# A change to a kernel

A Trainium2 kernel in Tile. Each change is traced through the code before it is run; then its result is given, and at the end why.

## The inputs

From the reference program:

~~~python
kernel_name = 'mk_adaln_d2_jaxref_r4_a226e6'
~~~

The reference program's inputs, by name, type and shape:

~~~text
L0_attn_x: float32 [8, 1024, 256]
L0_attn_W_query: float32 [256, 256]
L0_attn_W_key: float32 [256, 256]
L0_attn_W_value: float32 [256, 256]
L0_attn_W_proj: float32 [256, 256]
L0_attn_b_proj: float32 [256]
L0_ffn_W_r: float32 [256, 256]
L0_ffn_W_k: float32 [256, 256]
L0_ffn_W_v: float32 [256, 256]
L0_ffn_mu_r: float32 [256]
L0_ffn_mu_k: float32 [256]
L0_c: float32 [8, 256]
L0_wmod: float32 [256, 1536]
L1_attn_Wq: float32 [256, 256]
L1_attn_Wk: float32 [256, 256]
L1_attn_Wv: float32 [256, 256]
L1_attn_Wo: float32 [256, 256]
L1_ffn_W: float32 [256, 256]
L1_ffn_b: float32 [256]
L1_ffn_lora_down: float32 [4, 100]
L1_ffn_lora_up: float32 [50, 4]
L1_ffn_down_aux: float32 [100, 256]
L1_ffn_up_aux: float32 [256, 50]
L1_c: float32 [8, 256]
L1_wmod: float32 [256, 1536]
~~~

## The kernel

This version passes the check below.

~~~python
from contextlib import ExitStack
import numpy as np
import concourse.bass as bass
import concourse.tile as tile
from concourse import mybir
from concourse._compat import with_exitstack
from concourse.masks import make_identity
F32 = mybir.dt.float32
F32R = mybir.dt.float32r
BF16 = mybir.dt.bfloat16
AF = mybir.ActivationFunctionType
ALU = mybir.AluOpType
B, T, D, H, DH = 8, 1024, 256, 16, 16
P = 128
NB = T // P
NBIG = -3.0e38
VW = 17
GW = 4752.0
HB, YB, PTB, LAG, PAB, SMB, STB = 4, 6, 3, 1, 2, 3, 2
NQ, NK = 4, 6
S1, S2, AD = 1, 1, 1
XB = 3
NPRE, NPOST = 11, (19, 12)
DBG = True
LEAD, PINM, PINS = 0.8, False, True
PRE = (0.9, 2.9), (2.6, 4.0)
PRE_FIRST = 0.5
POST = (1.6, 3.6), (4.2, 5.9)
@with_exitstack
def kernel_body(
    ctx: ExitStack,
    tc: tile.TileContext,
    x_in,
    wq0, wk0, wv0, wp0, bp0,
    wr0, wkf0, wvf0, mur0, muk0,
    ct0, wmod0,
    wq1, wk1, wv1, wo1,
    wf1, bf1, ldT, luT, daux, uauxT,
    ct1, wmod1,
    rows, rope,
    out,
    units=None,
):
    nc = tc.nc
    PE, ACT, DVE, POOL, SP = nc.tensor, nc.scalar, nc.vector, nc.gpsimd, nc.sync
    cp = ctx.enter_context(tc.tile_pool(name="cp", bufs=1))
    wp = ctx.enter_context(tc.tile_pool(name="wp", bufs=2))
    sp = ctx.enter_context(tc.tile_pool(name="sp", bufs=2))
    ps = ctx.enter_context(tc.tile_pool(name="ps", bufs=1, space=bass.MemoryType.PSUM))
    dp = ctx.enter_context(tc.tile_pool(name="dp", bufs=1, space=bass.MemoryType.DRAM))
    def pa(name):
        return ps.tile([P, 512], F32, tag="pa", name=name, bufs=PAB)
    def small(name):
        return sp.tile([P, D], F32, tag="small", name=name, bufs=2)
    ident = cp.tile([P, P], F32, tag="ident", name="ident")
    make_identity(nc, ident)
    mask = cp.tile([P, 512], BF16, tag="mask", name="mask")
    POOL.memset(mask, 0.0)
    POOL.affine_select(mask[:, 512 - P :], mask[:, 512 - P :], [[-1, P]], ALU.is_ge, NBIG,
                       base=0, channel_multiplier=1)
    pw = cp.tile([P, 4], F32, tag="pw", name="pw")
    POOL.memset(pw, -0.5)
    NROW = 64
    scr = {(l, i, n): dp.tile([4, 2, NROW, 2, T], F32R, tag=f"scr{n}{l}{i}", name=f"scr{n}{l}{i}")
           for l in range(2) for i in range(2) for n in "qk"}
    def init_rows(l, i, c):
        tok = slice(c * 512, (c + 1) * 512)
        for n in "qk":
            POOL.dma_start(scr[l, i, n][:, :, 0:16, :, tok], rows[l, "qk".index(n), ..., tok])
    qt = [cp.tile([P, 2, 2, 512], F32R, tag=f"qt{i}", name=f"qt{i}") for i in range(NQ)]
    kh = [cp.tile([P, 2, 512], F32R, tag=f"kh{i}", name=f"kh{i}") for i in range(NK)]
    vt = [cp.tile([P, NB, 288], F32, tag=f"vt{i}", name=f"vt{i}") for i in range(2)]
    def init_q(i, eng):
        for e in range(2):
            eng.memset(qt[i][64 * (1 - e) : 64 * (2 - e), e].bitcast(F32), 0.0)
    def init_v(i):
        POOL.memset(vt[i][:, :, H * VW :], 0.0)
        POOL.memset(vt[i][:, :, 0 : H * VW].rearrange("p j (h w) -> p j h w", w=VW)[:, :, :, 16:17], 1.0)
    x1 = [dp.tile([T, D], F32, tag=f"x1_{b}", name=f"x1_{b}") for b in range(B)]
    modT, gates, silu = {}, {}, {}
    def mod_start(l, ct):
        c = cp.tile([P, 2, B], F32, tag=f"mod_c{l}", name=f"mod_c{l}")
        SP.dma_start(c, ct.rearrange("(k p) b -> p k b", p=P))
        e = cp.tile([P, 2, B], F32, tag=f"mod_e{l}", name=f"mod_e{l}")
        ACT.activation(e, c, AF.Exp, scale=-1.0)
        DVE.tensor_scalar(e, e, 1.0, None, ALU.add)
        DVE.reciprocal(e, e)
        DVE.tensor_tensor(c, c, e, ALU.mult)
        silu[l] = c
        modT[l] = cp.tile([P, 4, 2, B], F32, tag=f"modT{l}", name=f"modT{l}")
        gates[l] = dp.tile([B, 2, D], F32, tag=f"gates{l}", name=f"gates{l}")
    def mod_part(l, wmod, ch):
        s, m = silu[l], modT[l]
        w = sp.tile([P, 2, D], F32, tag="wst", name=f"wmod{l}_{ch}")
        SP.dma_start(w, wmod.rearrange("(k p) n -> p k n", p=P)[:, :, ch * D : (ch + 1) * D])
        p = pa(f"pmod{l}_{ch}")
        fslot = {0: 0, 1: 1, 3: 2, 4: 3}
        if ch in fslot:
            for f in range(2):
                for k in range(2):
                    PE.matmul(p[:, f * B : (f + 1) * B], w[:, k, f * P : (f + 1) * P], s[:, k, :],
                              start=(k == 0), stop=(k == 1))
            DVE.tensor_scalar(m[:, fslot[ch], :, :], p[:, 0 : 2 * B].rearrange("p (f b) -> p f b", f=2),
                              1.0 if ch in (1, 4) else 0.0, None, ALU.add)
        else:
            for k in range(2):
                PE.matmul(p[:B, :D], s[:, k, :], w[:, k, :], start=(k == 0), stop=(k == 1))
            g = small(f"gate{l}_{ch}")[:B]
            DVE.tensor_copy(g, p[:B, :D])
            a = small(f"gabs{l}_{ch}")[:B]
            DVE.scalar_tensor_tensor(a, g, -1.0, g, ALU.mult, ALU.max)
            DVE.tensor_scalar(a, a, 0.25, None, ALU.max)
            DVE.tensor_scalar(g, g, 0.0, 2.0, ALU.is_ge, ALU.mult)
            DVE.scalar_tensor_tensor(g, g, 1.0, a, ALU.subtract, ALU.mult)
            SP.dma_start(gates[l][:, 0 if ch == 2 else 1, :], g)
    mu = cp.tile([P, 2, 2], F32, tag="mu", name="mu")
    SP.dma_start(mu[:, 0, :], mur0.rearrange("(k p) -> p k", p=P))
    SP.dma_start(mu[:, 1, :], muk0.rearrange("(k p) -> p k", p=P))
    def split(dst, src):
        DVE.tensor_copy(dst[:, 0], src)
        POOL.tensor_tensor(dst[:, 1], src, dst[:, 0].bitcast(F32), ALU.subtract)
    def weight(w, tag, name):
        raw = sp.tile([P, 2, D], F32, tag="wst", name=f"raw_{name}")
        SP.dma_start(raw, w.rearrange("(k p) n -> p k n", p=P))
        hl = wp.tile([P, 2, 2, D], F32R, tag=tag, name=f"w_{name}", bufs=1)
        split(hl, raw)
        return hl
    def gated(raw_src, g_bc, tag, name, scale=None):
        raw = sp.tile([P, 2, D], F32, tag="wst", name=f"rawg_{name}")
        SP.dma_start(raw, raw_src.rearrange("(k p) n -> p k n", p=P))
        wg = sp.tile([P, 2, D], F32, tag="wst", name=f"wg_{name}")
        gb = g_bc.unsqueeze(1).broadcast_to((P, 2, D))
        if scale is None:
            POOL.tensor_tensor(wg, raw, gb, ALU.mult)
        else:
            DVE.scalar_tensor_tensor(wg, raw, scale, gb, ALU.mult, ALU.mult)
        hl = wp.tile([P, 2, 2, D], F32R, tag=tag, name=f"wgs_{name}", bufs=1)
        split(hl, wg)
        return hl
    W = {}
    TERMS = ((0, 0), (0, 1), (1, 0))
    def layer_weights(l):
        if l == 0:
            W["q"], W["k"], W["v"] = (weight(w, t, f"{t}0") for w, t in ((wq0, "wq"), (wk0, "wk"), (wv0, "wv")))
        else:
            W["q"], W["k"], W["v"] = (weight(w, t, f"{t}1") for w, t in ((wq1, "wq"), (wk1, "wk"), (wv1, "wv")))
    def ffn_weights():
        W["r"], W["kf"] = weight(wr0, "wr", "r0"), weight(wkf0, "wkf", "kf0")
    wtot = dp.tile([D, D], F32, tag="wtot", name="wtot")
    def lora_weight():
        ld = small("ld")
        SP.dma_start(ld[:100, 0:4], ldT)
        da = small("da")
        SP.dma_start(da[:100, :], daux)
        p1 = pa("p_l1")
        PE.matmul(p1[:4, :D], ld[:100, 0:4], da[:100, :], start=True, stop=True)
        t1 = small("t1")
        DVE.tensor_copy(t1[:4, :], p1[:4, :D])
        lu = small("lu")
        SP.dma_start(lu[:4, 0:50], luT)
        p2 = pa("p_l2")
        PE.matmul(p2[:50, :D], lu[:4, 0:50], t1[:4, :], start=True, stop=True)
        t2 = small("t2")
        DVE.tensor_copy(t2[:50, :], p2[:50, :D])
        ua = small("ua")
        SP.dma_start(ua[:50, :], uauxT)
        wt = sp.tile([P, 2, D], F32, tag="wst", name="wt")
        SP.dma_start(wt, wf1.rearrange("(k p) n -> p k n", p=P))
        p3 = pa("p_l3")
        for k in range(2):
            PE.matmul(p3[:, k * D : (k + 1) * D], t2[:50, k * P : (k + 1) * P], ua[:50, :], start=True, stop=True)
        DVE.tensor_tensor(wt, wt, p3.rearrange("p (k n) -> p k n", k=2), ALU.add)
        SP.dma_start(wtot.rearrange("(k p) n -> p k n", p=P), wt)
    bias_bc = {}
    def bias_load(l, src):
        t = cp.tile([P, D], F32, tag=f"bias{l}", name=f"bias{l}")
        SP.dma_start(t, src.partition_broadcast(P))
        bias_bc[l] = t
    def layernorm_T(l, which, b, xt, name, ys):
        st = sp.tile([P, 4, 6], F32, tag="st", name=f"st_{name}")
        mv = sp.tile([P, 4, 2], F32, tag="mv", name=f"mv_{name}")
        for j in range(4):
            DVE.bn_stats(st[:, j, :], xt[:, j, :])
            DVE.bn_aggr(mv[:, j, :], st[:, j, :])
        yield
        rs = sp.tile([P, 4], F32, tag="rs", name=f"rs_{name}")
        DVE.tensor_scalar(rs, mv[:, :, 1], 1e-5, None, ALU.add)
        POOL.tensor_tensor(rs, rs, pw, ALU.pow)
        nb = sp.tile([P, 4], F32, tag="nb", name=f"nb_{name}")
        DVE.scalar_tensor_tensor(nb, mv[:, :, 0], -1.0, rs, ALU.mult, ALU.mult)
        xn = xt if which == 0 else sp.tile([P, 4, D], F32, tag="xn", name=f"xn_{name}", bufs=1)
        for j in range(4):
            ACT.activation(xn[:, j, :], xt[:, j, :], AF.Identity, scale=rs[:, j : j + 1], bias=nb[:, j : j + 1])
        yield S1
        for k in range(2):
            pt = pa(f"ptr_{name}_{k}")
            for j in range(4):
                PE.transpose(pt[:, j * P : (j + 1) * P], xn[:, j, k * P : (k + 1) * P], ident)
            ACT.activation(ys[k], pt, AF.Identity,
                           scale=modT[l][:, 2 * which + 1, k, b : b + 1],
                           bias=modT[l][:, 2 * which, k, b : b + 1])
            yield
    def split_T(ys, name):
        hl = []
        for k in range(2):
            h = sp.tile([P, 512], F32R, tag="h2", name=f"h_{name}_{k}", bufs=HB)
            DVE.tensor_copy(h, ys[k])
            lo = sp.tile([P, 512], F32R, tag="l2", name=f"l_{name}_{k}", bufs=HB)
            POOL.tensor_tensor(lo, ys[k], h.bitcast(F32), ALU.subtract)
            hl.append((h, lo))
        return hl
    def ytile(name):
        return sp.tile([P, 512], F32, tag="y2", name=name, bufs=YB)
    def proj_T(p, w, hl, m):
        n = 0
        for k in range(2):
            for wi, xi in TERMS:
                PE.matmul(p, w[:, wi, k, m * P : (m + 1) * P], hl[k][xi], start=(n == 0), stop=(n == 5))
                n += 1
    def proj_tok(p, w, hl, j):
        n = 0
        for k in range(2):
            for wi, xi in TERMS:
                PE.matmul(p, hl[k][xi][:, j * P : (j + 1) * P], w[:, wi, k, :], start=(n == 0), stop=(n == 5))
                n += 1
    def src_x(l, b):
        return x_in[b] if l == 0 else x1[b]
    def load_x(l, b, c, name):
        xt = sp.tile([P, 4, D], F32, tag="x", name=name, bufs=XB)
        SP.dma_start(xt, src_x(l, b)[c * 512 : (c + 1) * 512, :].rearrange("(j p) d -> p j d", p=P))
        return xt
    def pre(u, c):
        l, b = divmod(u, B)
        if b == 0 and c == 0 and u != first:
            layer_weights(l)
            yield
        V = vt[u % 2]
        if True:
            tok = slice(c * 512, (c + 1) * 512)
            xt = load_x(l, b, c, f"xa_{u}_{c}")
            ys = [ytile(f"ya_{u}_{c}_{k}") for k in range(2)]
            yield from layernorm_T(l, 0, b, xt, f"a_{u}_{c}", ys)
            hl = split_T(ys, f"a_{u}_{c}")
            yield S2
            if l == 1:
                cs = sp.tile([P, 2, 512], F32, tag="cs", name=f"cs_{u}_{c}", bufs=1)
                SP.dma_start(cs, rope[:, :, tok].rearrange("s p t -> p s t"))
            for m in range(2):
                for n in ("q", "k"):
                    p = pa(f"p{n}_{u}_{c}_{m}")
                    proj_T(p, W[n], hl, m)
                    h = sp.tile([P, 512], F32R, tag="h2", name=f"{n}h_{u}_{c}_{m}", bufs=HB)
                    lo = sp.tile([P, 512], F32R, tag="l2", name=f"{n}l_{u}_{c}_{m}", bufs=HB)
                    if l == 0:
                        raw = ytile(f"raw{n}_{u}_{c}_{m}")
                        ACT.copy(raw, p)
                        DVE.tensor_copy(h, raw)
                        POOL.tensor_tensor(lo, raw, h.bitcast(F32), ALU.subtract)
                    else:
                        sw = ytile(f"sw{n}_{u}_{c}_{m}")
                        DVE.stream_shuffle(sw, p, SWAP)
                        t1 = ytile(f"rt{n}_{u}_{c}_{m}")
                        DVE.tensor_tensor(t1, p, cs[:, 0, :], ALU.mult)
                        POOL.tensor_tensor(sw, sw, cs[:, 1, :], ALU.mult)
                        POOL.tensor_tensor(t1, t1, sw, ALU.add)
                        ACT.copy(h, t1)
                        POOL.tensor_tensor(lo, t1, h.bitcast(F32), ALU.subtract)
                    dst = scr[l, u % 2, n].rearrange("g e r m t -> (g e) r m t")
                    for t, part in enumerate((h, lo, h) if n == "q" else (h, h, lo)):
                        SP.dma_start(dst[:, 16 + 16 * t : 32 + 16 * t, m, tok].bitcast(F32), part.bitcast(F32))
                    yield
            for jj in range(2):
                p = pa(f"pv_{u}_{c}_{jj}")
                for j2 in range(2):
                    proj_tok(p[:, j2 * D : (j2 + 1) * D], W["v"], hl, 2 * jj + j2)
                j0 = 4 * c + 2 * jj
                ACT.copy(
                    V[:, j0 : j0 + 2, 0 : H * VW].rearrange("p j (h w) -> p j h w", w=VW)[:, :, :, 0:DH],
                    p.rearrange("p (j h w) -> p j h w", j=2, w=DH),
                )
                yield
    QK, NKH = {}, [0]
    OWN, DONE, MDONE = {}, [], []
    def rowmax(u, c, g):
        if len(QK) < NQ:
            init_q(len(QK), POOL)
        Q = qt[len(QK) % NQ]
        K = [kh[(NKH[0] + i) % NK] for i in range(c + 1)]
        NKH[0] += c + 1
        if DBG:
            for q in (Q, *K):
                if OWN.get(id(q)) not in (None, *DONE):
                    print("VIOL", (u, c, g), OWN[id(q)])
                OWN[id(q)] = u, c, g
        QK[u, c, g] = Q, K
        sq, sk = scr[u // B, u % 2, "q"], scr[u // B, u % 2, "k"]
        for e in range(2):
            SP.dma_start(Q[64 * e : 64 * e + 64, e].bitcast(F32), sq[g, e, :, :, c * 512 : (c + 1) * 512].bitcast(F32))
        for i in range(c + 1):
            SP.dma_start(K[i].bitcast(F32), sk[g].rearrange("e r p t -> (e r) p t")[:, :, i * 512 : (i + 1) * 512].bitcast(F32))
        yield 1
        mx = sp.tile([P, 2, 2, 4], F32, tag="mx", name=f"mx_{u}_{g}_{c}")
        if c == 1:
            ml = sp.tile([P, 2, 2, 4], F32, tag="mlo", name=f"mlo_{u}_{g}")
        for p in range(2):
            for i in range(4):
                for hf in range(c + 1):
                    w = 512 if hf < c else P * (i + 1)
                    sm = [ps.tile([P, 512], F32, tag="sm", name=f"sm_{u}_{g}_{p}_{c}_{i}_{hf}_{e}", bufs=SMB) for e in range(2)]
                    for e in range(2):
                        PE.matmul(sm[e][:, :w], Q[:, e, p, i * P : (i + 1) * P], K[hf][:, p, 0:w], start=True, stop=True)
                    for e in range(2):
                        if hf < c:
                            DVE.tensor_reduce(ml[:, e, p, i : i + 1], sm[e][:, :w], mybir.AxisListType.X, ALU.max)
                        else:
                            dump = sp.tile([P, 512], BF16, tag="dump", name=f"dump_{u}_{g}_{p}_{c}_{i}_{e}")
                            DVE.tensor_tensor_reduce(dump[:, :w], sm[e][:, :w], mask[:, 512 - w :], -1.0, 3.0e38,
                                                     ALU.add, ALU.min, mx[:, e, p, i : i + 1])
                yield 4 * c + i + 1
        if c == 1:
            DVE.scalar_tensor_tensor(mx, ml, -1.0, mx, ALU.mult, ALU.min)
        pt = pa(f"pmx_{u}_{g}_{c}")
        PE.transpose(pt[:16, :P], mx.rearrange("q e p i -> q (e p i)"), ident)
        mt = sp.tile([16, P], F32R, tag="mt", name=f"mt_{u}_{g}_{c}")
        DVE.tensor_copy(mt, pt[:16, :P])
        for e in range(2):
            SP.dma_start(Q[64 * e : 64 * e + 1, e].bitcast(F32), mt[8 * e : 8 * e + 8].bitcast(F32))
        MDONE.append((u, c, g))
        yield 1
    CTX, ANCHOR = {}, []
    def attend(u, c, g):
        assert (u, c, g) in MDONE
        Q, K = QK[u, c, g]
        V = vt[u % 2]
        if g == 0 and c == 0:
            CTX[u] = dp.tile([2, 4, P, 512], F32, tag="ctx", name=f"ctx_{u}", bufs=2)
        pend = []
        def flush(pv, c, j, off, pt):
            for i4 in (3, 2, 1, 0):
                h = 8 * (i4 % 2) + 2 * g + i4 // 2
                PE.matmul(pv[32 * i4 : 32 * i4 + 32, off:512], V[:, j, VW * h : VW * h + 32],
                          pt[:, i4, 0 : 512 - off], start=(j == 0), stop=(j == 4 * c + 3))
            if j == 4 * c + 3:
                cu = sp.tile([P, 512], F32, tag="cu", name=f"cu_{u}_{g}_{c}", bufs=2)
                ACT.copy(cu, pv)
                SP.dma_start(CTX[u][c, g], cu)
        if True:
            pv = ps.tile([P, 512], F32, tag="pv", name=f"pvo_{u}_{g}_{c}", bufs=1)
            for j in range(4 * c + 4):
                off = max(0, P * j - 512 * c)
                w = 512 - off
                pt = sp.tile([P, 4, 512], F32, tag="pt", name=f"pt_{u}_{g}_{c}_{j}", bufs=PTB)
                n = 2 if w <= 256 else 1
                for p0 in range(0, 2, n):
                    st = [ps.tile([P, 512], F32, tag="st" if STB else "pa", name=f"st_{u}_{g}_{c}_{j}_{p0}_{e}", bufs=STB or PAB) for e in range(2)]
                    for p in range(p0, p0 + n):
                        for e in range(2):
                            mm_ = PE.matmul(
                                st[e][:, (p - p0) * w : (p - p0 + 1) * w],
                                K[j // 4][64 * e : 64 * e + 64, p, (j % 4) * P : (j % 4 + 1) * P],
                                Q[64 * e : 64 * e + 64, e, p, off:512], start=True, stop=True)
                            ANCHOR.append(mm_)
                    for e in range(2):
                        ACT.activation(pt[:, 2 * e + p0 : 2 * e + p0 + n, :w],
                                       st[e][:, : n * w].rearrange("k (p q) -> k p q", p=n), AF.Exp, scale=0.25)
                if P * j >= 512 * c:
                    POOL.affine_select(pt[:, :, 0:P], pt[:, :, 0:P], [[0, 4], [1, P]], ALU.is_ge, 0.0,
                                       base=0, channel_multiplier=-1)
                pend.append((pv, c, j, off, pt))
                if len(pend) > LAG:
                    flush(*pend.pop(0))
                yield max(w, 200) / GW
        for args in pend:
            flush(*args)
    CARRY, WG = {}, {}
    def post(u, c):
        l, b = divmod(u, B)
        rdr = dp.tile([16, 512], F32, tag="rdr", name=f"rdr_{u}_{c}", bufs=3)
        rec = sp.tile([64, P], F32, tag="rec", name=f"rec_{u}_{c}")
        SP.dma_start(rec, CTX[u][c].rearrange("g (i r) (a f) -> (g i) r a f", r=32, f=P)[:, 16])
        DVE.reciprocal(rec, rec)
        SP.dma_start(rdr.rearrange("h (a f) -> (h a) f", f=P), rec)
        if c == 0:
            g_bc = sp.tile([P, 2, D], F32, tag="gbc", name=f"gbc_{u}", bufs=1)
            SP.dma_start(g_bc, gates[l][b].partition_broadcast(P))
            if l == 0:
                wo = gated(wp0, g_bc[:, 0], "wo", f"p_{u}")
                wf = gated(wvf0, g_bc[:, 1], "wf", f"v_{u}", scale=0.5)
            else:
                wo = gated(wo1, g_bc[:, 0], "wo", f"o_{u}")
                wf = gated(wtot, g_bc[:, 1], "wf", f"f_{u}")
            bb = sp.tile([P, D], F32, tag="bb", name=f"bb_{u}")
            POOL.tensor_tensor(bb, bias_bc[l], g_bc[:, l], ALU.mult)
            WG[u] = wo, wf, bb
        wo, wf, bb = WG[u]
        yield
        if True:
            ctx_n = []
            for p in range(2):
                cx = ytile(f"cx_{u}_{c}_{p}")
                SP.dma_start(cx, CTX[u][c].rearrange("g (e p r) t -> p (g e) r t", p=2, r=32)[p, :, 0:DH])
                rb = ytile(f"rb_{u}_{c}_{p}")
                SP.dma_start(rb, rdr.rearrange("(g e p) t -> p (g e) t", g=4, e=2)[p]
                             .rearrange("h (o t) -> h o t", o=1).broadcast_to((8, DH, 512)))
                POOL.tensor_tensor(rb, cx, rb, ALU.mult)
                ctx_n.append(rb)
            yield
            hl = split_T(ctx_n, f"c_{u}_{c}")
            yield S2
            xt = load_x(l, b, c, f"xb_{u}_{c}")
            POOL.tensor_tensor(xt, xt, bb.unsqueeze(1).broadcast_to((P, 4, D)), ALU.add) if l == 0 else None
            for jj in range(2):
                p = pa(f"po_{u}_{c}_{jj}")
                for j2 in range(2):
                    proj_tok(p[:, j2 * D : (j2 + 1) * D], wo, hl, 2 * jj + j2)
                xs = xt[:, 2 * jj : 2 * jj + 2, :].rearrange("p j d -> p (j d)")
                DVE.tensor_tensor(xs, xs, p, ALU.add)
                yield
            ys = [ytile(f"yf_{u}_{c}_{k}") for k in range(2)]
            yield from layernorm_T(l, 1, b, xt, f"f_{u}_{c}", ys)
            if l == 0:
                new = sp.tile([P, 2, 1], F32, tag="carry", name=f"carry_{u}_{c}")
                for k in range(2):
                    ACT.copy(new[:, k, :], ys[k][:, 511:512])
                ds_ = []
                for k in range(2):
                    d = ytile(f"d_{u}_{c}_{k}")
                    DVE.tensor_tensor(d[:, 1:512], ys[k][:, 1:512], ys[k][:, 0:511], ALU.subtract)
                    if c == 0:
                        DVE.tensor_copy(d[:, 0:1], ys[k][:, 0:1])
                    else:
                        DVE.tensor_tensor(d[:, 0:1], ys[k][:, 0:1], CARRY[u][:, k, :], ALU.subtract)
                    ds_.append(d)
                CARRY[u] = new
                yield
                mixed = []
                for s_ in range(2):
                    mixed.append([])
                    for k in range(2):
                        h = sp.tile([P, 512], F32R, tag="h2", name=f"mh_{u}_{c}_{s_}_{k}", bufs=HB)
                        lo = sp.tile([P, 512], F32R, tag="l2", name=f"ml_{u}_{c}_{s_}_{k}", bufs=HB)
                        t = ds_[k] if s_ == 1 else ytile(f"mx_{u}_{c}_{k}")
                        DVE.scalar_tensor_tensor(t, ds_[k], mum1[:, s_, k : k + 1], ys[k], ALU.mult, ALU.add)
                        DVE.tensor_copy(h, t)
                        POOL.tensor_tensor(lo, t, h.bitcast(F32), ALU.subtract)
                        mixed[s_].append((h, lo))
                    yield S2
                    if s_ == 0:
                        sig = sp.tile([P, 4, D], F32, tag="sc", name=f"sig_{u}_{c}", bufs=1)
                        for jj in range(2):
                            p = pa(f"pr_{u}_{c}_{jj}")
                            for j2 in range(2):
                                proj_tok(p[:, j2 * D : (j2 + 1) * D], W["r"], mixed[0], 2 * jj + j2)
                            ACT.activation(sig[:, 2 * jj : 2 * jj + 2, :], p.rearrange("p (j d) -> p j d", j=2),
                                           AF.Tanh, scale=0.5)
                            yield
                kas = []
                for m in range(2):
                    p = pa(f"pk_{u}_{c}_{m}")
                    proj_T(p, W["kf"], mixed[1], m)
                    kr_ = ytile(f"kr_{u}_{c}_{m}")
                    ACT.activation(kr_, p, AF.Relu)
                    POOL.tensor_tensor(kr_, kr_, kr_, ALU.mult)
                    kas.append(kr_)
                    yield
                hl = split_T(kas, f"k_{u}_{c}")
                yield S2
                for jj in range(2):
                    p = pa(f"pf_{u}_{c}_{jj}")
                    for j2 in range(2):
                        proj_tok(p[:, j2 * D : (j2 + 1) * D], wf, hl, 2 * jj + j2)
                    xs = xt[:, 2 * jj : 2 * jj + 2, :].rearrange("p j d -> p (j d)")
                    ss = sig[:, 2 * jj : 2 * jj + 2, :].rearrange("p j d -> p (j d)")
                    DVE.scalar_tensor_tensor(ss, ss, 1.0, p, ALU.add, ALU.mult)
                    POOL.tensor_tensor(xs, xs, ss, ALU.add)
                    yield
                SP.dma_start(x1[b][c * 512 : (c + 1) * 512, :].rearrange("(j p) d -> p j d", p=P), xt)
            else:
                hl = split_T(ys, f"f_{u}_{c}")
                POOL.tensor_tensor(xt, xt, bb.unsqueeze(1).broadcast_to((P, 4, D)), ALU.add)
                yield S2
                for jj in range(2):
                    p = pa(f"pf_{u}_{c}_{jj}")
                    for j2 in range(2):
                        proj_tok(p[:, j2 * D : (j2 + 1) * D], wf, hl, 2 * jj + j2)
                    xs = xt[:, 2 * jj : 2 * jj + 2, :].rearrange("p j d -> p (j d)")
                    DVE.tensor_tensor(xs, xs, p, ALU.add)
                    yield
                SP.dma_start(out[b, c * 512 : (c + 1) * 512, :].rearrange("(j p) d -> p j d", p=P), xt)
    SWAP = [(i // 16) * 16 + (i % 16 + 8) % 16 for i in range(32)]
    seq = list(range(2 * B)) if units is None else units
    first = seq[0]
    mum1 = cp.tile([P, 2, 2], F32, tag="mum1", name="mum1")
    def run(gen):
        n = 0
        for _ in gen:
            n += 1
        return n
    def chain(*gens):
        for g_ in gens:
            if g_ is not None:
                yield from g_
    def setup():
        init_v(1)
        for ch in (2, 3, 4, 5):
            mod_part(0, wmod0, ch)
            yield
        DVE.tensor_scalar(mum1, mu, -1.0, None, ALU.add)
        bias_load(0, bp0)
        bias_load(1, bf1)
        ffn_weights()
        yield
        for c in range(2):
            init_rows(0, 1, c)
            for i in range(2):
                init_rows(1, i, c)
        mod_start(1, ct1)
        for ch in range(6):
            mod_part(1, wmod1, ch)
            yield
        lora_weight()
        yield
    init_rows(0, 0, 0)
    mod_start(0, ct0)
    for ch in (1, 0):
        mod_part(0, wmod0, ch)
    init_v(0)
    layer_weights(0)
    run(pre(first, 0))
    run(rowmax(first, 0, 0))
    init_rows(0, 0, 1)
    NPIECE = {}
    class Stream:
        def __init__(self, gen, t0, t1, n, key=None, pin=False):
            self.pin, self.key = pin, key
            self.gen, self.t0, self.t1, self.n, self.done, self.live = gen, t0, t1, n, 0, True
        def advance(self, t):
            if self.pin and len(ANCHOR) >= AD:
                with tc.issue_after(ANCHOR[-AD].ins):
                    self.emit(t)
            else:
                self.emit(t)
        def emit(self, t):
            want = (t - self.t0) * self.n / (self.t1 - self.t0) if t < self.t1 else 10**9
            while self.live and self.done < want:
                step = next(self.gen, 0)
                if step == 0:
                    self.live = False
                    if self.key:
                        NPIECE[self.key] = self.done
                else:
                    self.done += step or 1
    dur = 1352 / GW, 3400 / GW
    tasks = [(u, c, g) for u in seq for c in range(2) for g in range(4)]
    streams = [Stream(setup(), 0, 1.5, 12)]
    t = 0.0
    for n, (u, c, g) in enumerate(tasks):
        if n:
            t0 = t - LEAD
            t1 = t0 + dur[c]
            if u == first and c == 1:
                t0 = max(t0, PRE_FIRST)
            streams.append(Stream(rowmax(u, c, g), t0, t1, 54 if c else 22, f"m{c}", PINM))
        t += dur[c]
    for s, u in enumerate(seq):
        l = u // B
        for c in range(2):
            t0, t1 = POST[c]
            streams.append(Stream(post(u, c), 4 * s + t0, 4 * s + t1, NPOST[l], f"post{l}", PINS))
            if s + 1 < len(seq):
                t0, t1 = PRE[c]
                streams.append(Stream(pre(seq[s + 1], c), 4 * s + t0, 4 * s + t1, NPRE, f"pre{l}", PINS))
    streams.append(Stream(pre(first, 1), 0, PRE_FIRST, NPRE, "pre0", PINS))
    streams.sort(key=lambda x: x.t0)
    t = 0.0
    for task in tasks:
        for step in attend(*task):
            t += step
            for st in streams:
                if st.live and st.t0 < t:
                    st.advance(t)
        DONE.append(task)
    for st in streams:
        run(st.gen)
    if DBG:
        print(NPIECE)
def _rows():
    sl = (2.0 ** (-8.0 * np.arange(1, H + 1, dtype=np.float32) / np.float32(H))).astype(np.float32)
    m, ex = np.frexp(sl.astype(np.float64))
    hi = np.ldexp(np.round(m * 4096.0) / 4096.0, ex)
    lo = sl.astype(np.float64) - hi
    pos = np.arange(T, dtype=np.float64)
    a = np.zeros((2, 2, 4, 2, 16, 2, T), np.float64)
    a[:, 1, :, :, 0] = 1.0
    for g in range(4):
        for e in range(2):
            for p in range(2):
                h = 8 * p + 2 * g + e
                for r, s in ((1, hi[h]), (3, lo[h])):
                    a[0, 0, g, e, r, p] = s
                    a[0, 0, g, e, r + 1, p] = -pos
                    a[0, 1, g, e, r, p] = pos
                    a[0, 1, g, e, r + 1, p] = s
    return a.astype(np.float32)
def _rope():
    inv = (np.float32(1.0) / np.float32(10000.0) ** (np.arange(0, DH, 2, dtype=np.float32) / np.float32(DH))).astype(np.float32)
    fr = np.outer(np.arange(T, dtype=np.float32), inv).astype(np.float32)
    emb = np.concatenate([fr, fr], axis=-1)
    cos, sin = np.cos(emb).T, np.sin(emb).T
    sin = sin * np.where(np.arange(DH) < DH // 2, -1.0, 1.0)[:, None]
    return np.ascontiguousarray(np.stack([np.tile(cos, (8, 1)), np.tile(sin, (8, 1))]).astype(np.float32))
def _consts():
    return ("rows", _rows()), ("rope", _rope())
_INS = [
    ("x_in", "L0_attn_x", False),
    ("wq0", "L0_attn_W_query", False), ("wk0", "L0_attn_W_key", False), ("wv0", "L0_attn_W_value", False),
    ("wp0", "L0_attn_W_proj", False), ("bp0", "L0_attn_b_proj", False),
    ("wr0", "L0_ffn_W_r", True), ("wkf0", "L0_ffn_W_k", True), ("wvf0", "L0_ffn_W_v", True),
    ("mur0", "L0_ffn_mu_r", False), ("muk0", "L0_ffn_mu_k", False),
    ("ct0", "L0_c", True), ("wmod0", "L0_wmod", False),
    ("wq1", "L1_attn_Wq", True), ("wk1", "L1_attn_Wk", True), ("wv1", "L1_attn_Wv", True), ("wo1", "L1_attn_Wo", True),
    ("wf1", "L1_ffn_W", True), ("bf1", "L1_ffn_b", False),
    ("ldT", "L1_ffn_lora_down", True), ("luT", "L1_ffn_lora_up", True),
    ("daux", "L1_ffn_down_aux", False), ("uauxT", "L1_ffn_up_aux", True),
    ("ct1", "L1_c", True), ("wmod1", "L1_wmod", False),
]
def kernel(**inputs):
    import concourse.bacc as bacc
    from concourse.bass_utils import run_bass_kernel_spmd
    nc = bacc.Bacc("TRN2", target_bir_lowering=False, num_devices=1)
    arrays, args = {}, []
    for arg, name, flip in _INS:
        a = np.asarray(inputs[name])
        a = np.ascontiguousarray(a.T if flip else a)
        arrays[f"in_{arg}_dram"] = a
        args.append(nc.dram_tensor(f"in_{arg}_dram", a.shape, mybir.dt.from_np(a.dtype), kind="ExternalInput").ap())
    for arg, a in _consts():
        arrays[f"in_{arg}_dram"] = a
        args.append(nc.dram_tensor(f"in_{arg}_dram", a.shape, F32, kind="ExternalInput").ap())
    args.append(nc.dram_tensor("out_0_dram", (B, T, D), F32, kind="ExternalOutput").ap())
    with tile.TileContext(nc, schedule_with_timeline_sim=True) as tc:
        kernel_body(tc, *args)
    r = run_bass_kernel_spmd(nc, [arrays], core_ids=[0])
    return r.results[0]["out_0_dram"]
~~~

## The check

Each version is built for the chip and then run in the instruction-level simulator with its race detector on. The run must end, and the outputs must be finite and agree with the reference within bounds. A version can fail by a data race, a semaphore race, a deadlock, NaN or inf, wrong values, a read of memory that it has not written, or a refusal by the build. The simulator fills memory that was never written with NaN and refuses most reads of bytes that still belong to an earlier tile. Tile gives a tile its slot at its first write; tiles of one tag take their slots in the order in which the code first writes them, while other ready work may be reordered; a deadlock over slots is found when the kernel is built.

## Change 1, to the kernel above

~~~diff
--- before.py
+++ after.py
@@ -22,10 +22,13 @@
 XB = 3
 NPRE, NPOST = 11, (19, 12)
 DBG = True
-LEAD, PINM, PINS = 0.8, False, True
-PRE = (0.9, 2.9), (2.6, 4.0)
+JT = 0
+LEAD, PF, PINM, PINS = 1.0, 0.2, False, True
+PRE = (0.2, 1.1), (1.1, 2.0)
 PRE_FIRST = 0.5
-POST = (1.6, 3.6), (4.2, 5.9)
+POST = (5.0, 6.65), (6.65, 8.3)
+POSTB = (4.4, 5.5), (5.5, 6.6)
+POSTL = 2.7, 3.9
 @with_exitstack
 def kernel_body(
     ctx: ExitStack,
@@ -279,25 +282,23 @@
                     p.rearrange("p (j h w) -> p j h w", j=2, w=DH),
                 )
                 yield
-    QK, NKH = {}, [0]
-    OWN, DONE, MDONE = {}, [], []
-    def rowmax(u, c, g):
-        if len(QK) < NQ:
-            init_q(len(QK), POOL)
-        Q = qt[len(QK) % NQ]
-        K = [kh[(NKH[0] + i) % NK] for i in range(c + 1)]
-        NKH[0] += c + 1
-        if DBG:
-            for q in (Q, *K):
-                if OWN.get(id(q)) not in (None, *DONE):
-                    print("VIOL", (u, c, g), OWN[id(q)])
-                OWN[id(q)] = u, c, g
+    QK, NINIT = {}, [0]
+    def load_qk(u, c, g, qi, kis):
+        Q, K = qt[qi], [kh[i] for i, _ in kis]
         QK[u, c, g] = Q, K
+        if NINIT[0] == qi:
+            init_q(qi, POOL)
+            NINIT[0] += 1
         sq, sk = scr[u // B, u % 2, "q"], scr[u // B, u % 2, "k"]
         for e in range(2):
             SP.dma_start(Q[64 * e : 64 * e + 64, e].bitcast(F32), sq[g, e, :, :, c * 512 : (c + 1) * 512].bitcast(F32))
         for i in range(c + 1):
-            SP.dma_start(K[i].bitcast(F32), sk[g].rearrange("e r p t -> (e r) p t")[:, :, i * 512 : (i + 1) * 512].bitcast(F32))
+            if kis[i][1]:
+                SP.dma_start(K[i].bitcast(F32),
+                             sk[g].rearrange("e r p t -> (e r) p t")[:, :, i * 512 : (i + 1) * 512].bitcast(F32))
+        yield 1
+    def rowmax(u, c, g):
+        Q, K = QK[u, c, g]
         yield 1
         mx = sp.tile([P, 2, 2, 4], F32, tag="mx", name=f"mx_{u}_{g}_{c}")
         if c == 1:
@@ -325,11 +326,12 @@
         DVE.tensor_copy(mt, pt[:16, :P])
         for e in range(2):
             SP.dma_start(Q[64 * e : 64 * e + 1, e].bitcast(F32), mt[8 * e : 8 * e + 8].bitcast(F32))
-        MDONE.append((u, c, g))
+        MDONE.add((u, c, g))
         yield 1
     CTX, ANCHOR = {}, []
+    MDONE = set()
     def attend(u, c, g):
-        assert (u, c, g) in MDONE
+        assert (u, c, g) in MDONE, (u, c, g)
         Q, K = QK[u, c, g]
         V = vt[u % 2]
         if g == 0 and c == 0:
@@ -527,8 +529,6 @@
     init_v(0)
     layer_weights(0)
     run(pre(first, 0))
-    run(rowmax(first, 0, 0))
-    init_rows(0, 0, 1)
     NPIECE = {}
     class Stream:
         def __init__(self, gen, t0, t1, n, key=None, pin=False):
@@ -551,35 +551,66 @@
                 else:
                     self.done += step or 1
     dur = 1352 / GW, 3400 / GW
-    tasks = [(u, c, g) for u in seq for c in range(2) for g in range(4)]
+    tasks = []
+    for u in seq:
+        if u in (seq[0], seq[-1]):
+            tasks += [(u, c, g) for c in range(2) for g in range(4)]
+        else:
+            tasks += [(u, c, g) for g in range(4) for c in range(2)]
+    start = [0.0]
+    for u, c, g in tasks:
+        start.append(start[-1] + dur[c])
     streams = [Stream(setup(), 0, 1.5, 12)]
-    t = 0.0
+    qfree, kfree, nk = [0.0] * NQ, [0.0] * NK, 0
     for n, (u, c, g) in enumerate(tasks):
-        if n:
-            t0 = t - LEAD
-            t1 = t0 + dur[c]
-            if u == first and c == 1:
-                t0 = max(t0, PRE_FIRST)
-            streams.append(Stream(rowmax(u, c, g), t0, t1, 54 if c else 22, f"m{c}", PINM))
-        t += dur[c]
+        kis = []
+        for half in range(c + 1):
+            if half == 0 and c == 1 and tasks[n - 1] == (u, 0, g):
+                kis.append((last, False))
+            else:
+                kis.append((nk % NK, True))
+                nk += 1
+        last = kis[0][0]
+        t0 = max([start[n] - LEAD - PF, qfree[n % NQ]] + [kfree[i] for i, new in kis if new])
+        if u == first and c == 1:
+            t0 = max(t0, PRE_FIRST)
+        qfree[n % NQ] = start[n + 1]
+        for i, _ in kis:
+            kfree[i] = start[n + 1]
+        load, m = load_qk(u, c, g, n % NQ, kis), rowmax(u, c, g)
+        if n == 0:
+            run(load)
+            run(m)
+            continue
+        t1 = max(start[n] - LEAD, t0)
+        t2 = max(start[n] - LEAD + dur[c], min(t1 + dur[c] / 2, start[n] - 0.05))
+        if DBG and (t1 > start[n] - LEAD or t2 > start[n] - 0.03):
+            print("LATE", (u, c, g), t0 - start[n], t1 - start[n], t2 - start[n])
+        streams.append(Stream(load, t0, t0, 2))
+        streams.append(Stream(m, t1, t2, 54 if c else 22, f"m{c}", PINM))
+    init_rows(0, 0, 1)
     for s, u in enumerate(seq):
         l = u // B
         for c in range(2):
             t0, t1 = POST[c]
-            streams.append(Stream(post(u, c), 4 * s + t0, 4 * s + t1, NPOST[l], f"post{l}", PINS))
+            if s == len(seq) - 2:
+                t0, t1 = POSTB[c]
+            if s == len(seq) - 1:
+                t0, t1 = POSTL if c == 0 else (10, 10)
+            streams.append(Stream(post(u, c), 4 * s + t0 + JT, 4 * s + t1 + JT, NPOST[l], f"post{l}", PINS))
             if s + 1 < len(seq):
                 t0, t1 = PRE[c]
                 streams.append(Stream(pre(seq[s + 1], c), 4 * s + t0, 4 * s + t1, NPRE, f"pre{l}", PINS))
     streams.append(Stream(pre(first, 1), 0, PRE_FIRST, NPRE, "pre0", PINS))
     streams.sort(key=lambda x: x.t0)
     t = 0.0
-    for task in tasks:
+    for n, task in enumerate(tasks):
+        t = start[n]
         for step in attend(*task):
             t += step
             for st in streams:
-                if st.live and st.t0 < t:
-                    st.advance(t)
-        DONE.append(task)
+                if st.live and st.t0 < t - 1e-6:
+                    st.advance(t + 1e-6)
     for st in streams:
         run(st.gen)
     if DBG:
~~~

### Trace

1. Diff, in order.
 - Constants: `LEAD` 0.8→1.0, new `PF = 0.2`, new `PRE`, `POST`, `POSTB`, `POSTL`, `JT = 0`.
 - `rowmax` is split. `load_qk` picks `qt[qi]`, `kh[i]`, calls `init_q` and issues the loads from `scr`; `rowmax` keeps the `sm`, `mx`, `dump`, `pa`, `mt` work. `OWN`/`DONE` go; `MDONE` becomes a set.
 - The early `run(rowmax(first, 0, 0))` moves into the task loop, and `init_rows(0, 0, 1)` comes after that loop.
 - Task order: middle units run g outer and c inner, and share half 0 of K.
 - Stream times come from `qfree`, `kfree`, `start`. Post streams get special windows for the last two units; the dispatch loop gains a 1e-6 tolerance.

2. Time base. c=0 yields 512+384+256+200 = 1352, so 0.2845. c=1 adds 2048, so 3400 and 0.7155. A unit lasts 4.0. These equal `dur`, so `t` at the last yield of a task is `start[n+1]` to rounding, and a stream with that `t0` is held off by `st.t0 < t - 1e-6`. It starts only in the next `attend`, after the trailing flush. Closed.

3. Can a load overwrite a Q still in use? Middle c=1 task: task n-4 ends at `start[n-3]`, 1.2845 before `start[n]`, earlier than the 1.2 lead. Last unit, n=123: `qfree` is 60.0 while `start-1.2` is 59.65, so `t0` becomes 60.0. The `max` over `qfree` closes it.

4. Are the K slots right? Tasks 0–3 use 0,1,2,3; task 4 uses 4,5; 5: 0,1; 6: 2,3; 7: 4,5. Task 8 takes 0, and task 9 reuses 0 through `(last, False)` and adds 1. `last` is `kis[0][0]` of the previous task, and `kfree` of both is raised to the end of task 9. Loads of task 9 have a later `t0` than those of task 8. Closed.

5. Who fills what is loaded? For unit 0, c=1 loads start at 0.5, and `pre(first, 1)` stands earlier in the sorted list and drains at 0.5. For unit 1, loads start at 2.8; `pre(1, 1)` drains at 2.0, and `init_rows(0,1,c)` is in `setup`, drained at 1.5. `init_q` for slots 1–3 needs the loads emitted in order: all three have `t0 = 0` and the sort is stable. Closed.

6. Post and weights. `post(u,0)` opens at 4s+5.0, after the unit ends at 4s+4. `post(u-1,1)` drains at 4s+4.3 (for the last unit at 4s+2.6, by `POSTB`), so `wo`/`wf` with `bufs=1` do not overlap. `CTX[u+2]` appears at 4s+8, after the reads near 6.65. The last c=1 stream with (10, 10) is never dispatched in the loop and runs at the end. A stream with `t0 == t1` skips the division because `t < t1` is false. Closed.

7. Rowmax streams at startup. n=0 runs whole. For n=1: `start-LEAD-PF` is negative, `qfree` is 0, so `t0 = 0`, `t1 = 0`, and `t2 = max(-0.431, min(0.1423, 0.2345)) = 0.1423`. n=2: `max(-0.146, min(0.1423, 0.519)) = 0.1423`. n=3: `max(0.138, 0.1423) = 0.1423`. Three `rowmax` streams therefore share the window 0 to 0.1423.

8. What does the first dispatch emit? At t = 512/4752 = 0.1077, `want` is 0.1077·22/0.1423 ≈ 16.66. In a c=0 rowmax `done` goes 1 (first yield), 2, 4, 7, 11 for p=0, then 12, 14, 17. Each stream stops after p=1, i=2. Its p=1, i=3 step and its transpose of `mx` are left for the next dispatch at t = 0.1886. The written order is: stream 1 up to i=2, stream 2 likewise, stream 3 likewise, then the tails of 1, 2, 3.

9. Slots of `mx` in that order: `mx = sp.tile(..., tag="mx", ...)` has no `bufs`, so it takes the pool's 2. `mx_0` is finished. `mx_1` and `mx_2` take the two slots at their first `tensor_tensor_reduce`. Can `mx_3` get a slot? Its first write must wait for `mx_1` to be released, hence for `PE.transpose(pt[:16, :P], mx...)` of stream 1, which needs stream 1's p=1, i=3 reduces.

10. Could the scheduler pull stream 1's tail ahead? The tail needs two new `sm` tiles. Tag `sm` has `SMB = 3`, and tiles of a tag are first written in code order. Before the tail's pair come seven pairs, 14 `sm` tiles, of stream 3. Those 14 cannot pass through three slots unless stream 3's reduces read them, and each such reduce also writes `mx_3`. The first already waits for the slot. `dump`, two slots in the same code order, ties the same knot.

11. The cycle: stream 3's reduce waits for the release of `mx_1`; that waits for stream 1's transpose; that for the last reduces of stream 1; those for their `sm` tiles; those for stream 3's earlier `sm` tiles to be released; those for stream 3's reduces. No other slot or engine order opens it.

12. Did the older timing have this? With `LEAD = 0.8`, task 1 had window -0.515 to -0.231 and task 2 -0.231 to 0.053, so both drained whole at t = 0.1077; only task 3, 0.053 to 0.338, was partial, alone. At most one unfinished `mx` preceded a new one. The new clamp of three starts to 0 creates the triple interleave.

13. Elsewhere: in middle units a c=0 window is start-1.0 to start-0.7155 and c=1 spans start-1.0 to start-0.2845, so consecutive windows overlap mostly in twos, which two `mx` slots can serve. The startup case is earlier in the program and enough.

14. Weighing: Q/K reuse, load order and post windows close. The slot cycle over `mx` and `sm` at the first dispatch follows from the printed counts and does not depend on engine timing. The forecast is a deadlock over slots, found when the kernel is built.

Verdict before the run: it deadlocks (chance of passing: 8 in 100).

### Result

The version deadlocked.

~~~text
DeadlockException: Deadlock detected!
Tile cs_8_1_17491 (needed by I-17492, InstDMACopy from kernel.py::250) is waiting for a slot of tag 'cs' of pool 'sp' (bufs=1); all of that tag's slots are held by cs_8_0_16873.
Tile xa_2_0_2799 (needed by I-2800, InstDMACopy from kernel.py::233) is waiting for a slot of tag 'x' of pool 'sp' (bufs=3); all of that tag's slots are held by xa_0_1_588, xa_1_0_729, xa_1_1_1447.
Tile raw_r0_934 (needed by I-935, InstDMACopy from kernel.py::127) is waiting for a slot of tag 'wst' of pool 'sp' (bufs=2); all of that tag's slots are held by wmod0_4_757, wmod0_5_812.
Tile mx_0_3_0_531 (needed by I-537, InstCustomDveAnt from kernel.py::318) is waiting for a slot of tag 'mx' of pool 'sp' (bufs=2); all of that tag's slots are held by mx_0_1_0_407, mx_0_2_0_469.
Tile sm_0_3_0_0_1_0_1_541 (needed by I-543, InstMatmult from kernel.py::312) is waiting for a slot of tag 'sm' of pool 'ps' (bufs=3); all of that tag's slots are held by sm_0_3_0_0_0_0_0_532, sm_0_3_0_0_0_0_1_533, sm_0_3_0_0_1_0_0_540.
If the tiles on a line above must be live at the same time, raise bufs= for their tag or give some of them another tag.
  line 672, in kernel: with tile.TileContext(nc, schedule_with_timeline_sim=True) as tc:
~~~

## Why change 1 failed

Another version passed the same check. Against the failing version:

~~~diff
--- before.py
+++ after.py
@@ -561,6 +561,7 @@
     for u, c, g in tasks:
         start.append(start[-1] + dur[c])
     streams = [Stream(setup(), 0, 1.5, 12)]
+    mend = 0.0
     qfree, kfree, nk = [0.0] * NQ, [0.0] * NK, 0
     for n, (u, c, g) in enumerate(tasks):
         kis = []
@@ -582,8 +583,8 @@
             run(load)
             run(m)
             continue
-        t1 = max(start[n] - LEAD, t0)
-        t2 = max(start[n] - LEAD + dur[c], min(t1 + dur[c] / 2, start[n] - 0.05))
+        t1 = max(start[n] - LEAD, t0, mend)
+        mend = t2 = max(start[n] - LEAD + dur[c], min(t1 + dur[c] * 0.4, start[n] - 0.03))
         if DBG and (t1 > start[n] - LEAD or t2 > start[n] - 0.03):
             print("LATE", (u, c, g), t0 - start[n], t1 - start[n], t2 - start[n])
         streams.append(Stream(load, t0, t0, 2))
~~~

The clamp of `t0` to 0 causes it. For tasks 1, 2 and 3, `t1 = max(start[n] - LEAD, t0)` gives 0, and `t2` comes to half of `dur[0]`, 0.1423, so three `rowmax` streams share one window. At the first dispatch, t = 512/4752 = 0.1077, the target is 16.66 steps of 22. Each stream reaches 17 and stops after p=1, i=2, with its last reduces and its `PE.transpose` of `mx` unwritten.

Tag `mx` has two slots. The message names them: `mx_0_1_0_407` and `mx_0_2_0_469` hold both while `mx_0_3_0_531` waits. Their release needs the two tails, whose `sm` tiles come in code order after those of the third stream. The third stream's first reduce cannot run, and its `sm` tiles hold all three slots, as the `sm` line shows. The `x`, `cs` and `wst` lines are likely knock-on stalls.

The rule, from the check's text: tiles of one tag are first written in code order. `t1 = max(start[n] - LEAD, t0, mend)` makes the windows abut: 0 to 0.1138, 0.1138 to 0.2276, 0.2276 to 0.3414. At most one of these `mx` tiles is then unfinished when the next begins. That cures the cycle.

On a chip. The build stops while the instructions are being ordered, so no program exists and nothing reaches a chip.

The trace in hindsight. The forecast was right, and by the true cause. Steps 7 to 11 decided it: the shared window, the 16.66 target, the stop at 17 and the loop between `mx` and `sm` match the named tiles.

Step 13 is false: "consecutive windows overlap mostly in twos". In a middle unit the c=0 window ends at its start minus 0.7155, and the next c=1 task, starting 0.2845 later, opens at that same point; its own window ends where the following one opens. They abut.

Step 6's "opens at 4s+5.0, after the unit ends" is false for the last two units: 4s+4.4, and 4s+2.7, before the last unit ends, though its c=0 tasks end at 4s+1.138.

To carry over. When a change clamps the start times of paced generators, list the windows that now coincide and count how many generators can stand half emitted at one dispatch. Compare that count with the slots of each tile that lives from a generator's first step to its last.
